# A change to a kernel

A Trainium2 kernel in raw Bass. Each change is traced through the code before it is run; then its result is given, and at the end why.

## The inputs

From the reference program:

~~~python
kernel_name = 'mk_adj_preln_d2_adj_512_3db684'
~~~

The reference program's inputs, by name, type and shape:

~~~text
x: float32 [4096, 512]
adj: float32 [4096, 4096]
L0_gnn_W: float32 [8, 512, 64]
L0_gnn_a_origin: float32 [8, 64]
L0_gnn_a_dst: float32 [8, 64]
L1_gnn_Wks: float32 [8, 512, 64]
L1_gnn_Wqs: float32 [8, 512, 64]
L1_gnn_Wvs: float32 [8, 512, 64]
L1_gnn_Wo: float32 [8, 64, 512]
~~~

## The kernel

This version passes the check below. Parts that the changes do not touch are left out, as marked.

~~~python
import concourse.bass as bass
from concourse import mybir
from contextlib import ExitStack
F32 = mybir.dt.float32
BF16 = mybir.dt.bfloat16
FP16 = mybir.dt.float16
FP8 = mybir.dt.float8e4
U8 = mybir.dt.uint8
U16 = mybir.dt.uint16
ALU = mybir.AluOpType
ACT = mybir.ActivationFunctionType
AX = mybir.AxisListType
RMAX = bass.bass_isa.ReduceOp.max
P = 128
N = 4096
D = 512
H = 8
HD = D // H
NT = N // P
FC = D // P
PAIRS = H // 2
BLK = 512
NB = N // BLK
TB = BLK // P
CH = 4
# ... lines 26 to 29 left out
NARROW = 9.0
MX_TOP = 32768.0
E_TOP = 16384.0
HEADROOM1 = 60.0
W_TOP = 64.0
EDGE = 2.0
EDGE_BYTE = 64
# ... lines 37 to 42 stand in the diff
SHARED = [k for k in range(N // P) if k not in OWN]
BLOCKED = -2.0 ** 120
KB = 1024
def graph_layers(nc, x, adj, w0, a_dst, wk, wq, wv, wo, out):
    ctx = ExitStack()
    with ctx:
        def sb(name, shape, dt):
            return ctx.enter_context(nc.sbuf_tensor(name, shape, dt))
        def sem(name):
            return ctx.enter_context(nc.semaphore(name))
        adjt_dram = nc.dram_tensor("adjt_dram", [NT, P, N], U8, kind="Internal").ap()
        x1_dram = nc.dram_tensor("x1_dram", [N, D], F32, kind="Internal").ap()
        w_dram = nc.dram_tensor("w_dram", [4, P, 2 * FC * D], FP16, kind="Internal").ap()
        q_dram = nc.dram_tensor("q_dram", [NB, PAIRS, P, 2 * BLK], FP16, kind="Internal").ap()
        nodes = sb("nodes", [P, NT, D], F32)
        wide = sb("wide", [P, 96 * KB // 4], F32)
# ... lines 59 to 71 stand in the diff
        expt = part(work, 39 * KB, KB, F32).rearrange("p (t h) -> p t h", t=NT)
        esplit = part(work, 40 * KB, 3 * KB // 2, BF16).rearrange("p (t s h) -> p t s h", t=NT, s=3)
        esplit_pair = part(work, 40 * KB, 3 * KB // 2, FP16).rearrange("p (t s h) -> p t s h", t=NT, s=3)
        erest = part(work, 42 * KB, KB, F32).rearrange("p (t h) -> p t h", t=NT)
        adjf = part(work, 0, 16 * KB, F32).rearrange("p (c n) -> p c n", c=CH)
        edges = part(work, 16 * KB, 4 * KB, BF16).rearrange("p (b n) -> p b n", b=2)
        packed = part(work, 20 * KB, 4 * KB, U16).rearrange("p (s n) -> p s n", s=HALVES)
        turned = part(work, 24 * KB, 12 * KB, U16).rearrange("p (b g n) -> p b g n", b=AB, g=NT // 2)
        turned_bytes = part(work, 24 * KB, 12 * KB, U8).rearrange("p (b n) -> p b n", b=AB)
        adjt_bytes = part(work, 24 * KB, 12 * KB, U8).rearrange("p (b g n w) -> p b g n w", b=AB, g=NT // 2, w=2)
        adjt = part(work, 24 * KB, 12 * KB, FP8).rearrange("p (b g n w) -> p b g n w", b=AB, g=NT // 2, w=2)
        xt = part(work, 36 * KB, 4 * KB, F32).rearrange("p (b n) -> p b n", b=2)
        att0 = part(work, 42 * KB, 2 * KB, F32)
        halves = part(work, 0, 8 * KB, FP16).rearrange("p (j s n) -> p j s n", j=TB, s=2)
        wq_sb = part(work, 24 * KB, 8 * KB, FP16).rearrange("p (s c n) -> p s c n", s=2, c=FC)
        wk_sb = part(work, 8 * KB, 8 * KB, FP16).rearrange("p (s c n) -> p s c n", s=2, c=FC)
        wv_sb = part(work, 16 * KB, 8 * KB, FP16).rearrange("p (s c n) -> p s c n", s=2, c=FC)
        wo_sb = part(work, 24 * KB, 8 * KB, FP16).rearrange("p (s c n) -> p s c n", s=2, c=FC)
        hd = part(work, 32 * KB, 4 * KB, F32).rearrange("p (b n) -> p b n", b=2)
        keys = part(wide, 0, 64 * KB, FP16).rearrange("p (s r n) -> p s r n", s=2, r=PAIRS)
        htd = part(wide, 64 * KB, 16 * KB, FP16).rearrange("p (b s c n) -> p b s c n", b=2, s=2, c=FC)
        qst = part(wide, 80 * KB, 8 * KB, FP16).rearrange("p (r s n) -> p r s n", r=PAIRS, s=2)
        sq = part(wide, 88 * KB, 2 * KB, BF16).rearrange("p (b n) -> p b n", b=2)
        norm_max = part(wide, 90 * KB, 4 * NB * 8, F32)
        mask_all = part(wide, 64 * KB, 16 * KB, U8).rearrange("p (t k n) -> p t k n", t=TB, k=NT)
        mask = part(wide, 64 * KB, 16 * KB, U8).rearrange("p (t g n w) -> p t g n w", t=TB, g=NT // 2, w=2)
        qs = [part(wide, at * KB, 2 * KB, FP16).rearrange("p (s n) -> p s n", s=2) for at in (92, 94, 80, 82)]
# ... lines 99 to 101 left out
        prob = part(work, 0, PB * 4 * KB, F32).rearrange("p (b h n) -> p b h n", b=PB, h=2)
        mask_float = part(wide, 64 * KB, 16 * KB, FP8).rearrange("p (t g n w) -> p t g n w", t=TB, g=NT // 2, w=2)
        pool_sum = part(work, 16 * KB, 4 * KB, F32).rearrange("p (h n) -> p h n", h=2)
        own_sum = part(work, 20 * KB, 4 * KB, F32).rearrange("p (h n) -> p h n", h=2)
        xo = part(work, 40 * KB, 4 * KB, F32).rearrange("p (b n) -> p b n", b=2)
        ot = part(work, 32 * KB, 8 * KB, F32).rearrange("p (r n) -> p r n", r=PAIRS)
        ot_pair = part(work, 32 * KB, 8 * KB, FP16).rearrange("p (r s n) -> p r s n", r=PAIRS, s=2)
        identf = sb("identf", [P, P], F32)
        identb = sb("identb", [P, P], BF16)
        headones = sb("headones", [P, P], BF16)
        onesf = sb("onesf", [P, P], F32)
        loops = sb("loops", [P, P], U8)
        blocker = part(work, 44 * KB, 256, BF16)
        vscale = part(work, 44 * KB + 256, 128, F32)
# ... lines 116 to 120 left out
        rstd = sb("rstd", [P, NT], F32)
        nmr = sb("nmr", [P, NT], F32)
        small = sb("small", [P, 60], F32)
        ext = sb("ext", [P, 2 * H + 1], F32)
        ext_all = sb("ext_all", [P, 2 * H + 1], F32)
        mabs = sb("mabs", [P, NT], F32)
        wide_range = sb("wide_range", [P, 1], mybir.dt.int32)
        eps_c, room_c = small[:, 0:1], small[:, 1:2]
# ... lines 129 to 134 stand in the diff
        s_prod, s_root, alpha, neg_shift = (small[:, k:k + 1] for k in (44, 45, 46, 47))
        bank = [ctx.enter_context(nc.psum_tensor(f"bank{i}", [P, BLK], F32)) for i in range(6, 8)]
# ... lines 137 to 142 stand in the diff
        x_in = [sem(f"x_in{g}") for g in range(2 * AHEAD + 1)]
# ... lines 144 to 150 stand in the diff
        ext_done, ext_all_done = sem("ext_done"), sem("ext_all_done")
        tsub_done, exp_done = sem("tsub_done"), sem("exp_done")
        e_zero = sem("e_zero")
        e_hi, e_rest, e_mid, e_low = (sem(n) for n in ("e_hi", "e_rest", "e_mid", "e_low"))
        b_val, b_hi, b_rest, b_mid, b_low = (sem(n) for n in ("b_val", "b_hi", "b_rest", "b_mid", "b_low"))
        adj_in = [sem(f"adj_in{c}") for c in range(CH)]
# ... lines 157 to 165 left out
        w_in, w_out = sem("w_in"), sem("w_out")
        w_abs, w_max, w_inv, w_scale, w_scaled, w_hi, w_lo = (sem(n) for n in ("w_abs", "w_max", "w_inv", "w_scale", "w_scaled", "w_hi", "w_lo"))
# ... lines 168 to 186 left out
        CONSTS = 8 + len(OWN)
        PRODUCTS = [(a, b, c) for c in range(FC) for a, b in ((0, 0), (0, 1), (1, 0))]
# ... lines 189 to 201 left out
        after = {20: 0, 22: 1, 26: 2, 28: 3}
# ... lines 203 to 219 left out
        TURN_AT = {(NB - 3, 0): (0, 0), (NB - 3, 3): (0, 1), (NB - 2, 2): (1, 0), (NB - 1, 0): (1, 1), (NB - 1, 3): (2, 0)}
        def settled(engine):
            engine.sem_inc(waits_passed, 1)
        block = ctx.enter_context(nc.Block())
        @block.sync
        def _(sp):
            for r in range(PAIRS):
                sp.sem_inc(q_out[r], 16)
            for g in range(NB):
                sp.dma_start(nodes[:, g * TB:(g + 1) * TB, :].rearrange("p (a b) d -> p a b d", b=2),
                             x[g * BLK:(g + 1) * BLK, :].rearrange("(a p b) d -> p a b d", p=P, b=2)).then_inc(x_in[min(g, 2 * AHEAD)], 16)
                if g == 0:
                    for c in range(FC):
                        sp.dma_start(w0_sb[:, c, :].rearrange("p (h d) -> p h d", h=H),
                                     w0[:, c * P:(c + 1) * P, :].rearrange("h p d -> p h d")).then_inc(w0_in, 16)
                    sp.dma_start(adst, a_dst.rearrange("(o h) d -> o (h d)", o=1).broadcast_to([P, D])).then_inc(adst_in, 16)
            for m, w in enumerate((wq, wk, wv, wo)):
                for c in range(FC):
                    if m == 3:
                        sp.dma_start(wf[:, m, c * D:(c + 1) * D], wo[2 * c:2 * c + 2, :, :].rearrange("h d n -> (h d) n")).then_inc(w_in, 16)
                        continue
                    sp.dma_start(wf[:, m, c * D:(c + 1) * D].rearrange("p (h d) -> p h d", h=H),
# ... lines 242 to 253 left out
                sp.wait_ge(looped, n + 1)
                sp.dma_start(adjt_dram[n, :, :], turned_bytes[:, n % AB, :]).then_inc(adjt_out[n % AB], 16)
            def store_x1(t):
                sp.wait_ge(c_x1, 2 + t + 1)
                sp.dma_start(x1_dram[t * P:(t + 1) * P, :], nodes[:, t, :]).then_inc(x1_out if t < EARLY else x1_last_out, 16)
            for c in range(CH):
# ... lines 260 to 266 stand in the diff
                load_adj(1, c)
            store_split(2)
            store_split(3)
            for n in range(2, AB + 1):
                for c in range(CH):
                    load_adj(n, c)
            load_x(0)
            load_x(1)
            def load_split(dst, m, s):
                sp.dma_start(dst.rearrange("p s c n -> p (s c n)"), w_dram[m, :, :]).then_inc(s, 16)
            def load_projections():
                sp.wait_ge(w_out, 16 * 4)
# ... lines 279 to 311 left out
            def load_q(qb, r):
                sp.wait_ge(s_ready, STEPS * qb + NT * (r + 1))
                settled(sp)
                sp.dma_start(qs[r].rearrange("p s n -> p (s n)"),
                             q_dram[bass.ds(qb, 1), r, :, :].rearrange("o p n -> (o p) n")).then_inc(q_in[r], 16)
# ... lines 317 to 350 left out
            def load_x1(qb, r):
                sp.wait_ge(out_stored[r % 2], 16 * (2 * qb + r // 2 + 1))
                settled(sp)
                sp.dma_start(xo[:, r % 2, :], x1_dram[bass.ds(qb * BLK + r * P, P), :]).then_inc(xo_in[r % 2], 16)
            def store_out(qb, r):
                sp.wait_ge(out_ready, TB * qb + r + 1)
                settled(sp)
                sp.dma_start(out_rows[bass.ds(qb * (TB // 2) + r // 2, 1), r % 2, :, :].rearrange("o p d -> (o p) d"), xo[:, r % 2, :]).then_inc(out_stored[r % 2], 16)
# ... lines 359 to 367 left out
            for b in range(2):
                sp.sem_inc(out_stored[b], 16)
# ... lines 370 to 386 left out
        def _(pool):
            nc.gpsimd.memset(identf[:, :], 0.0).then_inc(zeroed, 1)
            nc.gpsimd.memset(identb[:, :], 0.0).then_inc(zeroed, 1)
            nc.gpsimd.memset(onesf[:, :], 1.0).then_inc(consts_ready, 1)
            nc.gpsimd.memset(eps_c, EPS).then_inc(consts_ready, 1)
            nc.gpsimd.memset(esplit[:, :, 2, :], 0.0).then_inc(e_zero, 1)
            nc.gpsimd.memset(vscale[:, :], 1.0).then_inc(zeroed, 1)
            pool.wait_ge(zeroed, 3)
            for kt in OWN:
                nc.gpsimd.memset(vscale[:, kt:kt + 1], float(EDGE_BYTE)).then_inc(consts_ready, 1)
# ... lines 397 to 407 stand in the diff
            def low_rows(g):
                for j in range(TB):
                    t = g * TB + j
                    pool.wait_ge(d_h, t + 1)
                    pool.wait_ge(d_h_hi, t + 1)
                    settled(pool)
                    nc.gpsimd.tensor_tensor(halves[:, j, 1, :], hd[:, j % 2, :], halves[:, j, 0, :], ALU.subtract).then_inc(d_h_lo, 1)
            def squares(g):
                for idx in range(8):
# ... lines 417 to 419 left out
                    nc.gpsimd.tensor_tensor(sq[:, idx % 2, :], high, high, ALU.mult).then_inc(d_sq, 1)
            pool.sem_inc(d_sq, 4)
            pool.sem_inc(d_h_lo, 2)
            low_rows(0)
            with pool.Fori(0, NB - 1) as g:
# ... lines 425 to 427 left out
            pool.sem_inc(pool_added, POOL_ADDS)
# ... lines 429 to 440 left out
                            nc.gpsimd.tensor_tensor(pool_sum, pool_sum, prob[:, shared_place(k) % PB, :, :], ALU.add).then_inc(pool_added, 1)
        @block.scalar
        def _(act):
            act.wait_ge(consts_ready, CONSTS)
            act.sem_inc(a_mx, 2)
            def std_a(g):
# ... lines 447 to 466 stand in the diff
                            act.wait_ge(w_scale, 1)
# ... lines 468 to 479 stand in the diff
                if n >= AB:
                    act.wait_ge(c_mm, 2 + n - AB + 1)
# ... lines 482 to 498 stand in the diff
            act.wait_ge(w_out, 16 * 4)
            act.wait_ge(b_flag, 1)
            is_wide = act.value_load(wide_range[0:1, 0:1], min_val=0, max_val=1)
            with act.If(is_wide > 0):
                nc.scalar.activation(esplit[:, :, 0, :], expt, ACT.Copy, scale=E_TOP).then_inc(e_hi, 1)
                act.wait_ge(e_rest, 1)
                nc.scalar.copy(esplit[:, :, 1, :], erest).then_inc(e_mid, 1)
                for g in range(len(GROUPS) + 1):
                    if g < len(GROUPS):
                        a, b = GROUPS[g]
                        act.wait_ge(b_val, g + 1)
                        nc.scalar.copy(emx[:, a:b, 0, :], nodes[:, a:b, :]).then_inc(b_hi, 1)
                    if g == 1:
                        turn(2, 1)
                    if g >= 1:
                        a, b = GROUPS[g - 1]
                        act.wait_ge(b_rest, g)
                        nc.scalar.copy(emx[:, a:b, 1, :], nodes[:, a:b, :]).then_inc(b_mid, 1)
            with act.Else():
                nc.scalar.activation(esplit_pair[:, :, 0, :], expt, ACT.Copy, scale=E_TOP).then_inc(e_hi, 1)
                for g, (a, b) in enumerate(GROUPS):
                    act.wait_ge(b_val, g + 1)
                    nc.scalar.copy(emx_pair[:, a:b, 0, :], nodes[:, a:b, :]).then_inc(b_hi, 1)
                    if g == 1:
                        turn(2, 1)
# ... lines 524 to 527 left out
            nc.scalar.activation(std[:, 0:EARLY], mv[:, 0:EARLY, 1], ACT.Sqrt, bias=eps_c).then_inc(std_done, 1)
            act.sem_inc(d_vout, 2)
            def norm_tile(t, j):
                row = nodes[:, bass.ds(t, 1), :].rearrange("p o d -> p (o d)")
                nc.scalar.activation(halves[:, j, 0, :], row, ACT.Relu, bias=nmr[:, bass.ds(t, 1)], scale=rstd[:, bass.ds(t, 1)]).then_inc(d_h_hi, 1)
                act.wait_ge(d_h_lo, t + 1)
                settled(act)
                nc.scalar.activation(hd[:, j % 2, :], row, ACT.Relu, bias=nmr[:, bass.ds(t, 1)], scale=rstd[:, bass.ds(t, 1)]).then_inc(d_h, 1)
            act.wait_ge(nmr_done, NB + 1)
# ... lines 537 to 542 left out
            nc.scalar.activation(std[:, EARLY:NT], mv[:, EARLY:NT, 1], ACT.Sqrt, bias=eps_c).then_inc(std_done, 1)
            act.wait_ge(x1_out, 16 * EARLY)
            act.wait_ge(nmr_done, NB + 2)
            def project(g, last):
                for j in range(TB):
# ... lines 548 to 550 left out
                    nc.scalar.activation(nodes[:, bass.ds(t, 1), :].rearrange("p o d -> p (o d)"), bank[2 + j % 2], ACT.Copy,
                                         scale=vscale[:, bass.ds(t, 1)]).then_inc(d_vout, 1)
                    if not last:
                        norm_tile(t + TB, j)
                for idx in range(8):
# ... lines 556 to 560 left out
                    nc.scalar.copy(projected(g, idx, 0), bank[4 + idx % 2]).then_inc(d_hi, 1)
# ... lines 562 to 567 left out
            nc.scalar.activation(small[:, 57:58], eps_c, ACT.Exp).then_inc(exp_there, 1)
            act.wait_ge(d_shift, 1)
            act.sem_inc(o_copied, 1)
            def copy_attention(qb, r, first=False):
# ... lines 572 to 574 left out
                nc.scalar.copy(ot[:, r, :], bank[6]).then_inc(o_copied, 1)
            def attention_high(qb, r):
                act.wait_ge(divided, PAIRS * qb + r + 1)
                nc.scalar.copy(ot_pair[:, r, 0, :], bank[7]).then_inc(ot_high, 1)
            def flip(qb, kt):
                act.wait_ge(mask_in[kt // KC], 16 * (qb + 1))
                nc.scalar.activation(mask[:, :, kt // 2, :, kt % 2], mask[:, :, kt // 2, :, kt % 2], ACT.Copy, bias=float(EDGE_BYTE), scale=-1.0).then_inc(flipped, 1)
            def exps(qb, first):
                for at, (kind, k) in enumerate(ring):
# ... lines 584 to 589 left out
                    if k % NT in OWN:
# ... lines 591 to 594 left out
                        nc.scalar.activation(own_prob[place % OB], sc, ACT.Exp, bias=neg_shift, scale=alpha).then_inc(own_exp, 1)
                    nc.scalar.activation(sc, sc, ACT.Exp, bias=neg_shift, scale=alpha).then_inc(s_exp, 1)
# ... lines 597 to 608 left out
            nc.scalar.copy(last_values, bank[6]).then_inc(o_copied, 1)
            for j in range(TB):
                cols = slice(j * P, (j + 1) * P)
                act.wait_ge(last_divided, j + 1)
                nc.scalar.copy(ot_pair[:, PAIRS - 1, 0, cols], last_values[:, cols]).then_inc(last_high, 1)
        @block.vector
        def _(dve):
# ... lines 616 to 622 stand in the diff
            def stats_a(g):
                for j in range(TB):
                    t = g * TB + j
                    nc.vector.bn_stats(stats[:, j, :], nodes[:, bass.ds(t, 1), :].rearrange("p o d -> p (o d)")).then_inc(stats_done, 1)
                for j in range(TB):
                    t = g * TB + j
                    dve.wait_ge(stats_done, t + 1)
                    settled(dve)
                    nc.vector.bn_aggr(mva[:, j, :], stats[:, j, :]).then_inc(mva_done, 1)
                dve.wait_ge(mva_done, TB * (g + 1))
                nc.vector.tensor_copy(mv[:, bass.ds(g * TB, TB), :], mva[:, :, :]).then_inc(aggr_done, TB)
            def factors_a(g):
                cols = bass.ds(g * TB, TB)
                dve.wait_ge(std_done, g + 1)
                settled(dve)
                nc.vector.reciprocal(rstd[:, cols], std[:, cols]).then_inc(rstd_done, 1)
                dve.wait_ge(rstd_done, g + 1)
# ... lines 640 to 649 stand in the diff
                                        adst, ALU.mult).then_inc(a_prod, 1)
                nc.vector.tensor_reduce(mabs[:, bass.ds(t, 1)], nodes[:, bass.ds(t, 1), :].rearrange("p o d -> p (o d)"),
                                        AX.X, ALU.max, apply_absolute_value=True).then_inc(a_mabs, 1)
                dve.wait_ge(a_prod, t + 1)
                nc.vector.tensor_reduce(tall[:, bass.ds(t, 1), :].rearrange("p o h -> p (o h)"),
                                        prod[:, j % 2, :].rearrange("p (h d) -> p h d", h=H), AX.X, ALU.add).then_inc(a_t, 1)
            def block_a(g, more_stats, more, weights=(), at=None):
                if more_stats:
# ... lines 658 to 665 stand in the diff
                                                apply_absolute_value=True).then_inc(w_abs, 1)
                    logits_a(t, j)
                    if j == 0 and more_stats:
                        factors_a(g + AHEAD)
                    if (at, j) in PACK_AT:
                        i = PACK_AT[at, j]
                        edges_of(i // CH, i % CH)
                        if i:
                            pack((i - 1) // CH, (i - 1) % CH)
            def edges_of(n, c):
# ... lines 676 to 678 left out
                nc.vector.tensor_scalar(edges[:, c % 2, :], adjf[:, c, :], 0.0, float(EDGE_BYTE), ALU.is_gt, ALU.mult).then_inc(c_cast, 1)
            def pack(n, c):
                h, at = c // (CH // HALVES), c % (CH // HALVES)
                if n and at == 0:
# ... lines 683 to 685 left out
                nc.vector.scalar_tensor_tensor(out=packed[:, h, at * (CW // 2):(at + 1) * (CW // 2)], in0=pairs[:, :, 1], scalar=256.0,
                                               in1=pairs[:, :, 0], op0=ALU.mult, op1=ALU.add).then_inc(c_pack, 1)
            def pack_tile(n):
                for c in range(CH):
                    edges_of(n, c)
                    if c:
                        pack(n, c - 1)
                pack(n, CH - 1)
            for g in range(AHEAD):
                dve.wait_ge(x_in[g], 16)
# ... lines 696 to 703 stand in the diff
                block_a(g, True, True)
            dve.wait_ge(x_in[2 * AHEAD], 16 * (NB - 2 * AHEAD))
            dve.wait_ge(w_in, 16 * 4 * FC)
            block_a(AHEAD, True, True, (0, 1))
            block_a(AHEAD + 1, True, True, (2, 3))
            dve.wait_ge(w_max, 1)
            nc.vector.tensor_scalar(wmax_all, wmax_all, 1e-12, None, ALU.max).then_inc(w_inv, 1)
            dve.wait_ge(w_inv, 1)
            nc.vector.reciprocal(wscale, wmax_all).then_inc(w_inv, 1)
            dve.wait_ge(w_inv, 2)
            nc.vector.tensor_scalar(wscale, wscale, W_TOP, None, ALU.mult).then_inc(w_scale, 1)
            nc.vector.scalar_tensor_tensor(out=out_over, in0=wmax_all[:, 2:3], scalar=1.0 / (W_TOP * W_TOP),
                                           in1=wmax_all[:, 3:4], op0=ALU.mult, op1=ALU.mult).then_inc(w_inv, 1)
            for g in range(AHEAD + 2, NB):
                block_a(g, g < NB - AHEAD, g < NB - 1, (), g)
            def norm_factors(n, a, b):
                dve.wait_ge(std_done, n)
                nc.vector.reciprocal(rstd[:, a:b], std[:, a:b]).then_inc(rstd_done, 1)
                dve.wait_ge(rstd_done, n)
                nc.vector.scalar_tensor_tensor(out=nmr[:, a:b], in0=mv[:, a:b, 0], scalar=-1.0, in1=rstd[:, a:b],
                                               op0=ALU.mult, op1=ALU.mult).then_inc(nmr_done, 1)
# ... lines 725 to 727 left out
            nc.vector.tensor_reduce(ext[:, 0:H], t_by_head, AX.X, ALU.max).then_inc(ext_done, 1)
            nc.vector.tensor_reduce(ext[:, H:2 * H], t_by_head, AX.X, ALU.min, negate=True).then_inc(ext_done, 1)
            nc.vector.tensor_reduce(ext[:, 2 * H:2 * H + 1], mabs[:, :], AX.X, ALU.max).then_inc(ext_done, 1)
            edges_of(2, CH - 1)
            dve.wait_ge(ext_all_done, 1)
            nc.vector.tensor_tensor(tall, tall, ext_all[:, 0:H].rearrange("p (o h) -> p o h", o=1).broadcast_to([P, NT, H]),
                                    ALU.subtract).then_inc(b_seq, 1)
            nc.vector.tensor_tensor(range8, ext_all[:, 0:H], ext_all[:, H:2 * H], ALU.add).then_inc(b_seq, 1)
            dve.wait_ge(b_seq, 2)
            nc.vector.tensor_reduce(t_range, range8, AX.X, ALU.max).then_inc(b_seq, 1)
            dve.wait_ge(b_seq, 3)
            nc.vector.tensor_scalar(room_c, t_range, NARROW, HEADROOM0, ALU.is_gt, ALU.mult).then_inc(tsub_done, 1)
            nc.vector.tensor_scalar(wide_range[:, :], t_range, NARROW, None, ALU.is_gt).then_inc(b_flag, 1)
            nc.vector.tensor_scalar(mx_over, ext_all[:, 2 * H:2 * H + 1], 1e-24, 1.0 / MX_TOP, ALU.max, ALU.mult).then_inc(b_seq, 1)
            dve.wait_ge(b_seq, 4)
            nc.vector.reciprocal(mx_scale, mx_over).then_inc(b_seq, 1)
            dve.wait_ge(b_seq, 5)
            nc.vector.tensor_scalar(mx_over, mx_over, E_TOP, None, ALU.mult).then_inc(b_seq, 1)
            def weigh(g):
# ... lines 747 to 749 left out
                nc.vector.scalar_tensor_tensor(out=v, in0=v, scalar=mx_scale, in1=e, op0=ALU.mult, op1=ALU.mult).then_inc(b_val, 1)
            def rest(g, high, out, done):
                a, b = GROUPS[g]
                nc.vector.tensor_tensor(out[:, a:b, :], nodes[:, a:b, :], high[:, a:b, 0, :], ALU.subtract).then_inc(done, 1)
            dve.wait_ge(b_seq, 6)
            dve.wait_ge(w_out, 16 * 4)
            dve.wait_ge(b_flag, 1)
            is_wide = dve.value_load(wide_range[0:1, 0:1], min_val=0, max_val=1)
            with dve.If(is_wide > 0):
# ... lines 759 to 762 left out
                nc.vector.scalar_tensor_tensor(out=erest, in0=expt, scalar=E_TOP, in1=esplit[:, :, 0, :],
                                               op0=ALU.mult, op1=ALU.subtract).then_inc(e_rest, 1)
                for g in range(len(GROUPS) + 1):
                    if g == 1:
                        dve.wait_ge(e_mid, 1)
                        dve.wait_ge(e_zero, 1)
                        nc.vector.tensor_tensor(esplit[:, :, 2, :], erest, esplit[:, :, 1, :], ALU.subtract).then_inc(e_low, 1)
# ... lines 770 to 773 left out
                    if g >= 1:
                        a, b = GROUPS[g - 1]
                        dve.wait_ge(b_mid, g)
                        nc.vector.tensor_tensor(emx[:, a:b, 2, :], nodes[:, a:b, :], emx[:, a:b, 1, :], ALU.subtract).then_inc(b_low, 1)
            with dve.Else():
# ... lines 779 to 781 left out
                nc.vector.scalar_tensor_tensor(out=esplit_pair[:, :, 1, :], in0=expt, scalar=E_TOP, in1=esplit_pair[:, :, 0, :],
                                               op0=ALU.mult, op1=ALU.subtract).then_inc(e_low, 1)
# ... lines 784 to 790 left out
            dve.wait_ge(consts_ready, CONSTS)
            nc.vector.tensor_scalar(blocker[:, :], identb[:, :], BLOCKED, None, ALU.mult).then_inc(blocker_ready, 1)
# ... lines 793 to 872 left out
            def add_own(qb, k, sc):
                pair = PAIRS * qb + k // NT
                if k % NT == OWN[0]:
                    dve.wait_ge(den_done, pair + 1)
                    nc.vector.tensor_scalar(own_sum, sc, float(EDGE_BYTE), None, ALU.mult).then_inc(p_masked, 1)
                else:
                    dve.wait_ge(p_masked, STEPS * (qb + 1) + own_tile(own_place(k) - 1) + 1)
                    nc.vector.scalar_tensor_tensor(out=own_sum, in0=sc, scalar=float(EDGE_BYTE), in1=own_sum,
                                                   op0=ALU.mult, op1=ALU.add).then_inc(p_masked, 1)
# ... lines 882 to 885 left out
            def invert(qb, r, j):
# ... lines 887 to 889 left out
                nc.vector.reciprocal(part_of, part_of).then_inc(rden_done, 1)
            def divide(qb, r):
                dve.wait_ge(rden_done, TB * (PAIRS * qb + r + 1))
                dve.wait_ge(o_copied, 1 + PAIRS * qb + r + 1)
                nc.vector.tensor_tensor(bank[7], ot[:, r, :], bank[7], ALU.mult).then_inc(divided, 1)
            def attention_low(qb, r):
                dve.wait_ge(ot_high, PAIRS * qb + r + 1)
                nc.vector.tensor_tensor(ot_pair[:, r, 1, :], bank[7], ot_pair[:, r, 0, :], ALU.subtract).then_inc(ot_done, 1)
            def add_x1(qb, r, src):
                dve.wait_ge(wo_done, TB * qb + r + 1)
                dve.wait_ge(xo_in[r % 2], 16 * (2 * qb + r // 2 + 1))
                nc.vector.scalar_tensor_tensor(out=xo[:, r % 2, :], in0=src, scalar=out_over, in1=xo[:, r % 2, :],
                                               op0=ALU.mult, op1=ALU.add).then_inc(out_ready, 1)
            def masks(qb, first):
                for at, (kind, k) in enumerate(ring):
# ... lines 905 to 914 left out
                    else:
# ... lines 916 to 920 left out
                        nc.vector.tensor_tensor(prob[:, place % PB, :, :].rearrange("p h (t n) -> p h t n", t=TB),
                                                score[at % SB][:, :, :].rearrange("p h (t n) -> p h t n", t=TB),
                                                mask[:, :, kt // 2, :, kt % 2].unsqueeze(1).broadcast_to([P, 2, TB, P]), ALU.mult).then_inc(p_masked, 1)
# ... lines 924 to 936 left out
            def divide_last(j):
# ... lines 938 to 940 left out
                nc.vector.tensor_tensor(last_values[:, cols], last_values[:, cols], bank[7][:, cols], ALU.mult).then_inc(last_divided, 1)
            def low_last(j):
                cols = slice(j * P, (j + 1) * P)
                dve.wait_ge(last_high, j + 1)
                nc.vector.tensor_tensor(ot_pair[:, PAIRS - 1, 1, cols], last_values[:, cols], ot_pair[:, PAIRS - 1, 0, cols],
                                        ALU.subtract).then_inc(last_low, 1)
            def add_x1_last(r):
# ... lines 948 to 953 left out
                nc.vector.scalar_tensor_tensor(out=rows, in0=score[r // 2][:, r % 2, :], scalar=out_over, in1=rows,
                                               op0=ALU.mult, op1=ALU.add).then_inc(out_ready, 1)
# ... lines 956 to 958 left out
                    low_last(j - 1)
                divide_last(j)
            add_x1_last(0)
            low_last(TB - 1)
            for r in range(1, TB):
                add_x1_last(r)
# ... lines 965 to 999 stand in the diff
                for s in range(parts):
                    nc.tensor.matmul(bank[u], w, emx_parts[:, k, s, :], start=first and s == 0, stop=last_k and s == parts - 1)
                return nc.tensor.matmul(bank[AB + u][:, 0:3 * H], w, e_parts[:, k, :, :].rearrange("p s h -> p (s h)"),
                                        start=first, stop=last_k)
            def turned_there(t, h):
                pe.wait_ge(turned_in[t % AB][h], 16 * (t // AB + 1))
            def attend_three(*how):
# ... lines 1007 to 1010 left out
                for g, (a, b) in enumerate(GROUPS + [(NT, NT)]):
                    if g < len(GROUPS):
                        pe.wait_ge(b_low, g + 1)
                    for t in range(AB):
# ... lines 1015 to 1019 left out
                        for k in keys_now:
                            if k % (NT // HALVES) == 0:
                                turned_there(t, k // (NT // HALVES))
                            last = gather(t, k, k == 0, k == NT - 1, *how)
                            if k == t // 2 * 2 + 1:
                                last.then_inc(c_first, 1)
                            if k == NT - 1:
                                last.then_inc(c_mm, 1)
            UNDER = range(64 // 3, 72 // 3)
            def attend(t, *how):
# ... lines 1030 to 1036 left out
                for n, k in enumerate(order):
                    last = gather(t, k, n == 0, n == NT - 1, *how)
                    if n == 1:
                        last.then_inc(c_first, 1)
                    if t == NT - 1 and n == 1 + len(UNDER):
                        last.then_inc(c_early, 1)
                last.then_inc(c_mm, 1)
# ... lines 1044 to 1053 left out
            def norm(g, idx):
                pe.wait_ge(d_sq, 4 + g * 8 + idx + 1)
                pe.wait_ge(d_nmax, g * 8 + idx + 1)
                nc.tensor.matmul(bank[6 + idx % 2], headones[:, :], sq[:, idx % 2, :], start=True, stop=True).then_inc(d_nrm, 1)
            def project(g, u, i, first_block, last_block):
# ... lines 1059 to 1061 left out
                for j in range(TB):
                    t = g * TB + j
                    pe.wait_ge(d_vout, t + 1)
                    for n, (hs, ws, c) in enumerate(PRODUCTS):
                        last = nc.tensor.matmul(bank[2 + j % 2], htd[:, u, hs, c, j * P:(j + 1) * P], wv_sb[:, ws, c, :],
                                                start=n == 0, stop=n == len(PRODUCTS) - 1)
                    last.then_inc(d_v, 1)
# ... lines 1069 to 1072 left out
                for idx in range(8):
# ... lines 1074 to 1078 left out
                    for n, (ws, hs, c) in enumerate(PRODUCTS):
                        last = nc.tensor.matmul(bank[4 + idx % 2], w[:, ws, c, pair * P:(pair + 1) * P], htd[:, u, hs, c, :],
                                                start=n == 0, stop=n == len(PRODUCTS) - 1)
                    last.then_inc(d_qk, 1)
# ... lines 1083 to 1101 left out
            def scores(qb, k, buf):
# ... lines 1103 to 1105 left out
                for n, (ks, s) in enumerate(((0, 0), (0, 1), (1, 0))):
                    for e in range(2):
                        rows = slice(e * HD, (e + 1) * HD)
                        last = nc.tensor.matmul(score[buf][:, e, :], keys[rows, ks, r, kt * P:(kt + 1) * P],
# ... lines 1110 to 1112 left out
            def block_out(qb, k, buf):
# ... lines 1114 to 1117 left out
                for e in range(2):
                    for f in range(2):
                        cols = slice(f * HD, (f + 1) * HD)
                        last = nc.tensor.matmul(score[buf][cols, e, :], blocker[:, cols], mask_float[:, :, kt // 2, :, kt % 2], start=False, stop=True)
                last.then_inc(s_ready, 1)
            def output(qb, r, buf):
                pe.wait_ge(ot_done, 1 + PAIRS * (qb + 1))
                for n, (os, ws, c) in enumerate(PRODUCTS):
                    last = nc.tensor.matmul(score[buf][:, 0, :], ot_pair[:, c, os, r * P:(r + 1) * P], wo_sb[:, ws, c, :],
                                            start=n == 0, stop=n == len(PRODUCTS) - 1)
                last.then_inc(wo_done, 1)
            def values(qb, k):
# ... lines 1130 to 1139 left out
                for e in range(2):
                    last = nc.tensor.matmul(bank[6][e * HD:(e + 1) * HD, :],
# ... lines 1142 to 1144 left out
            def denominators(qb, r):
                pe.wait_ge(ot_done, PAIRS * qb + r + 1)
                pe.wait_ge(sums_joined, 1 + PAIRS * qb + r + 1)
                for e in range(2):
                    last = nc.tensor.matmul(bank[7][e * HD:(e + 1) * HD, :], onesf[:, 0:HD], own_sum[:, e, :], start=True, stop=True)
# ... lines 1150 to 1195 left out
            def output_last(r, pairs):
                products = [p for p in PRODUCTS if p[2] in pairs]
                for n, (os, ws, c) in enumerate(products):
                    last = nc.tensor.matmul(score[r // 2][:, r % 2, :], ot_pair[:, c, os, r * P:(r + 1) * P], wo_sb[:, ws, c, :],
                                            start=n == 0 and c == 0, stop=n == len(products) - 1 and c == PAIRS - 1)
                return last
            def denominators_last(sums, first):
                for e in range(2):
                    last = nc.tensor.matmul(bank[7][e * HD:(e + 1) * HD, :], onesf[:, 0:HD], sums[:, e, :], start=first, stop=not first)
# ... lines 1205 to 1235 left out
~~~

## The check

Each version is built for the chip and then run in the instruction-level simulator with its race detector on. The run must end, and the outputs must be finite and agree with the reference within bounds. A version can fail by a data race, a semaphore race, a deadlock, NaN or inf, wrong values, a read of memory that it has not written, or a refusal by the build. The simulator fills memory that was never written with NaN and refuses most reads of bytes that still belong to an earlier tile. The race detector takes semaphore waits and drains, with what follows from them, as order. Queue order serves between TensorE's matmuls and transposes, except in the row-tile case below; on another engine it does not order a compute instruction's write after an earlier compute instruction's read, whatever the distance. It also counts as data races, when nothing orders them, two engines on one PSUM bank and 32-partition quadrant, reads included; two matmuls from different row tiles of one tiling mode into one bank and quadrant; and two Pool instructions in which different Q7 cores both read or both write the same 16 partitions, the cores being counted from each operand's start partition. A wait on an engine's compute instruction covers its earlier compute instructions. Most reads of SBUF or PSUM bytes last written under another tensor's name are refused, padding included.

## Change 1, to the kernel above

~~~diff
--- before.py
+++ after.py
@@ -37,6 +37,7 @@
 AB = 3
 HALVES = 2
 SB = 3
+ROWS = 8
 PB = 4
 OB = 2
 OWN = (5, 9, 11, 15, 17, 19, 25, 29, 31)
@@ -59,13 +60,15 @@
         work = sb("work", [P, 45568 // 4], F32)
         def part(region, at, nbytes, dt):
             return region[:, at // 4:(at + nbytes) // 4].bitcast(dt)
-        hta = part(wide, 0, 4 * KB, F32).rearrange("p (b c n) -> p b c n", b=2, c=FC)
-        ha = part(wide, 4 * KB, 8 * KB, F32).rearrange("p (b n) -> p b n", b=TB)
-        w0_sb = part(wide, 12 * KB, 8 * KB, F32).rearrange("p (c n) -> p c n", c=FC)
-        adst = part(wide, 20 * KB, 2 * KB, F32)
-        prod = part(wide, 22 * KB, 4 * KB, F32).rearrange("p (b n) -> p b n", b=2)
+        halves_a = part(wide, 0, 16 * KB, FP16).rearrange("p (b s n) -> p b s n", b=ROWS, s=2)
+        w0_sb = part(wide, 16 * KB, 8 * KB, F32).rearrange("p (c n) -> p c n", c=FC)
+        adst = part(wide, 24 * KB, 2 * KB, F32)
         wf = part(wide, 28 * KB, 32 * KB, F32).rearrange("p (m n) -> p m n", m=4)
-        wsplit = part(wide, 60 * KB, 32 * KB, FP16).rearrange("p (m s n) -> p m s n", m=4, s=2)
+        wsplit = [part(wide, at * KB, 8 * KB, FP16).rearrange("p (s n) -> p s n", s=2) for at in (60, 28, 36, 44)]
+        hta = part(wide, 68 * KB, 16 * KB, FP16).rearrange("p (b s c n) -> p b s c n", b=ROWS, s=2, c=FC)
+        w0_split = part(wide, 84 * KB, 8 * KB, FP16).rearrange("p (s c n) -> p s c n", s=2, c=FC)
+        prod = part(wide, 92 * KB, 4 * KB, F32).rearrange("p (b n) -> p b n", b=2)
+        ha = [part(work, at * KB, 2 * KB, F32) for at in (36, 42)]
         emx = part(wide, 0, 96 * KB, BF16).rearrange("p (t s n) -> p t s n", t=NT, s=3)
         emx_pair = part(wide, 0, 96 * KB, FP16).rearrange("p (t s n) -> p t s n", t=NT, s=3)
         tall = part(work, 38 * KB, KB, F32).rearrange("p (t h) -> p t h", t=NT)
@@ -129,6 +132,7 @@
         mx_scale, mx_over, t_range = small[:, 2:3], small[:, 3:4], small[:, 4:5]
         range8 = small[:, 10:18]
         den8, rden8 = small[:, 18:26], small[:, 26:34]
+        w0_max, w0_over, w0_scale, w0_top = small[:, 5:7], small[:, 7:8], small[:, 8:9], small[:, 9:10]
         wmax, wmax_all, wscale, out_over = small[:, 34:38], small[:, 48:52], small[:, 52:56], small[:, 56:57]
         nm2_two, nm2_max = ext[0:2, 0:2], ext[0:2, 2:3]
         nm2, nm2_all = small[:, 40:42], small[:, 42:44]
@@ -137,6 +141,7 @@
         score = [ctx.enter_context(nc.psum_tensor(f"score{i}", [P, 2, BLK], F32)) for i in range(SB)]
         bank = [sc[:, e, :] for sc in score for e in range(2)] + [b[:, :] for b in bank]
         AHEAD = 2
+        NORMED = 6
         EARLY = NT - TB
         consts_ready, waits_passed = sem("consts_ready"), sem("waits_passed")
         zeroed = sem("zeroed")
@@ -144,7 +149,9 @@
         w0_in, adst_in = sem("w0_in"), sem("adst_in")
         stats_done, aggr_done = sem("stats_done"), sem("aggr_done")
         std_done, rstd_done, nmr_done = sem("std_done"), sem("rstd_done"), sem("nmr_done")
-        a_h, a_tr, a_ht, a_mm, a_mx = sem("a_h"), sem("a_tr"), sem("a_ht"), sem("a_mm"), sem("a_mx")
+        a_h, a_h_lo, a_mm, a_mx = sem("a_h"), sem("a_h_lo"), sem("a_mm"), sem("a_mx")
+        row_in = [sem(f"row_in{b}") for b in range(NORMED)]
+        w0_seq, w0_sent, w0_hi, w0_lo = sem("w0_seq"), sem("w0_sent"), sem("w0_hi"), sem("w0_lo")
         mva_done = sem("mva_done")
         a_prod, a_t = sem("a_prod"), sem("a_t")
         a_mabs, b_seq, b_flag = sem("a_mabs"), sem("b_seq"), sem("b_flag")
@@ -260,7 +267,7 @@
                 load_adj(0, c)
             def store_split(m):
                 sp.wait_ge(w_lo, m + 1)
-                sp.dma_start(w_dram[m, :, :], wsplit[:, m, :, :].rearrange("p s n -> p (s n)")).then_inc(w_out, 16)
+                sp.dma_start(w_dram[m, :, :], wsplit[m].rearrange("p s n -> p (s n)")).then_inc(w_out, 16)
             store_split(0)
             store_split(1)
             for c in range(CH):
@@ -397,11 +404,17 @@
             for m in (identf, identb):
                 nc.gpsimd.affine_select(out=m[:, :], in_=m[:, :], compare_op=ALU.not_equal, fill=1.0, base=0,
                                         pattern=[[-1, P]], channel_multiplier=1).then_inc(consts_ready, 1)
-            pool.wait_ge(w_abs, 4)
-            nc.gpsimd.partition_all_reduce(wmax_all, wmax, P, RMAX).then_inc(w_max, 1)
-            for m in range(4):
-                pool.wait_ge(w_hi, m + 1)
-                nc.gpsimd.tensor_tensor(wsplit[:, m, 1, :], wf[:, m, :], wsplit[:, m, 0, :], ALU.subtract).then_inc(w_lo, 1)
+            pool.sem_inc(a_h_lo, 2)
+            for t in range(NT):
+                pool.wait_ge(a_h, 2 * t + 2)
+                nc.gpsimd.tensor_tensor(halves_a[:, t % ROWS, 1, :], ha[t % 2], halves_a[:, t % ROWS, 0, :], ALU.subtract).then_inc(a_h_lo, 1)
+                if t == TB * (AHEAD + 2) + NORMED:
+                    pool.wait_ge(w_abs, 4)
+                    nc.gpsimd.partition_all_reduce(wmax_all, wmax, P, RMAX).then_inc(w_max, 1)
+                m = (t - TB * (AHEAD + 2) - NORMED - 1) // 2
+                if t > TB * (AHEAD + 2) + NORMED and t % 2 and m < 4:
+                    pool.wait_ge(w_hi, m + 1)
+                    nc.gpsimd.tensor_tensor(wsplit[m][:, 1, :], wf[:, m, :], wsplit[m][:, 0, :], ALU.subtract).then_inc(w_lo, 1)
             pool.wait_ge(ext_done, 3)
             nc.gpsimd.partition_all_reduce(ext_all[:, :], ext[:, :], P, RMAX).then_inc(ext_all_done, 1)
             nc.gpsimd.tensor_tensor(small[:, 58:59], eps_c, eps_c, ALU.mult).then_inc(pool_back, 1)
@@ -447,20 +460,38 @@
                 act.wait_ge(aggr_done, TB * (g + 1))
                 settled(act)
                 nc.scalar.activation(std[:, bass.ds(g * TB, TB)], mv[:, bass.ds(g * TB, TB), 1], ACT.Sqrt, bias=eps_c).then_inc(std_done, 1)
-            def norm_a(g, j):
-                t = g * TB + j
-                if j == 0:
-                    act.wait_ge(nmr_done, g + 1)
-                act.wait_ge(a_tr, t + 1)
-                nc.scalar.activation(ha[:, j, :], nodes[:, bass.ds(t, 1), :].rearrange("p o d -> p (o d)"), ACT.Relu,
-                                     bias=nmr[:, bass.ds(t, 1)], scale=rstd[:, bass.ds(t, 1)]).then_inc(a_h, 1)
-            def block_a(g, more_stats, more, weights=(), at=None):
-                if more_stats:
+            def norm_a(t):
+                if t % TB == 0:
+                    act.wait_ge(nmr_done, t // TB + 1)
+                if t >= ROWS:
+                    act.wait_ge(row_in[(t - ROWS) % NORMED], 16 * ((t - ROWS) // NORMED + 1))
+                nc.scalar.activation(halves_a[:, t % ROWS, 0, :], nodes[:, t, :], ACT.Relu,
+                                     bias=nmr[:, t:t + 1], scale=rstd[:, t:t + 1]).then_inc(a_h, 1)
+                act.wait_ge(a_h_lo, t + 1)
+                nc.scalar.activation(ha[t % 2], nodes[:, t, :], ACT.Relu,
+                                     bias=nmr[:, t:t + 1], scale=rstd[:, t:t + 1]).then_inc(a_h, 1)
+            def turn_row(t):
+                act.wait_ge(a_h_lo, 2 + t + 1)
+                if t >= ROWS:
+                    act.wait_ge(a_mm, 2 + t - ROWS + 1)
+                nc.scalar.dma_start(hta[:, t % ROWS, :, :, :].rearrange("p s c n -> p (s c) n"),
+                                    halves_a[:, t % ROWS, :, :].rearrange("p s n -> p (s n)"), transpose=True).then_inc(row_in[t % NORMED], 16)
+            def split_w0():
+                act.wait_ge(w0_seq, 6)
+                for c in range(FC):
+                    nc.scalar.activation(w0_sb[:, c, :], w0_sb[:, c, :], ACT.Copy, scale=w0_scale).then_inc(w0_hi, 1)
+                for c in range(FC):
+                    act.wait_ge(w0_hi, c + 1)
+                    nc.scalar.copy(w0_split[:, 0, c, :], w0_sb[:, c, :]).then_inc(w0_hi, 1)
+            def block_a(g, weights=()):
+                if g + AHEAD < NB:
                     std_a(g + AHEAD)
                 for j in range(TB):
                     t = g * TB + j
-                    if more:
-                        norm_a(g + 1, j)
+                    if t + NORMED < NT:
+                        norm_a(t + NORMED)
+                    if t + NORMED - 1 < NT:
+                        turn_row(t + NORMED - 1)
                     if weights:
                         m = weights[j // 2]
                         if j % 2 == 0:
@@ -468,12 +499,13 @@
                             nc.scalar.activation(wf[:, m, :], wf[:, m, :], ACT.Copy, scale=wscale[:, m:m + 1]).then_inc(w_scaled, 1)
                         else:
                             act.wait_ge(w_scaled, m + 1)
-                            nc.scalar.copy(wsplit[:, m, 0, :], wf[:, m, :]).then_inc(w_hi, 1)
+                            if m:
+                                act.wait_ge(w_lo, m)
+                            nc.scalar.copy(wsplit[m][:, 0, :], wf[:, m, :]).then_inc(w_hi, 1)
                     act.wait_ge(a_mm, 2 + t + 1)
-                    settled(act)
-                    nc.scalar.copy(nodes[:, bass.ds(t, 1), :].rearrange("p o d -> p (o d)"), bank[2 + j % 2]).then_inc(a_mx, 1)
-                    if (at, j) in TURN_AT:
-                        turn(*TURN_AT[at, j])
+                    nc.scalar.activation(nodes[:, t, :], bank[2 + j % 2], ACT.Copy, scale=w0_over).then_inc(a_mx, 1)
+                    if (g, j) in TURN_AT:
+                        turn(*TURN_AT[g, j])
             def turn(n, h):
                 b = n % AB
                 act.wait_ge(c_pack, CH * n + CH // HALVES * (h + 1))
@@ -482,17 +514,20 @@
                     act.wait_ge(adjt_out[b], 16 * (n // AB))
                 per = NT // 2 // HALVES
                 nc.scalar.dma_start(turned[:, b, h * per:(h + 1) * per, :], packed[:, h, :], transpose=True).then_inc(turned_in[b][h], 16)
-            for g in range(AHEAD):
-                std_a(g)
-                if g == 0:
-                    for j in range(TB):
-                        norm_a(0, j)
-            with act.Fori(0, AHEAD + 2) as g:
-                block_a(g, True, True)
-            block_a(AHEAD + 2, True, True, (0, 1), AHEAD + 2)
-            block_a(AHEAD + 3, True, True, (2, 3), AHEAD + 3)
-            block_a(NB - 2, False, True, (), NB - 2)
-            block_a(NB - 1, False, False, (), NB - 1)
+            std_a(0)
+            for t in range(TB):
+                norm_a(t)
+                if t:
+                    turn_row(t - 1)
+            turn_row(TB - 1)
+            split_w0()
+            std_a(1)
+            for t in range(TB, NORMED):
+                norm_a(t)
+                if t > TB:
+                    turn_row(t - 1)
+            for g in range(NB):
+                block_a(g, {AHEAD + 2: (0, 1), AHEAD + 3: (2, 3)}.get(g, ()))
             act.wait_ge(tsub_done, 1)
             nc.scalar.activation(expt, tall, ACT.Exp, bias=room_c).then_inc(exp_done, 1)
             act.wait_ge(exp_done, 1)
@@ -616,7 +651,6 @@
             for e in range(2):
                 for f in range(2):
                     nc.vector.memset(headones[e * HD:(e + 1) * HD, f * HD:(f + 1) * HD], float(e == f)).then_inc(consts_ready, 1)
-            dve.sem_inc(a_ht, 2)
             dve.sem_inc(c_cast, CH)
             dve.sem_inc(c_acc, 2)
             dve.sem_inc(c_x1, 2)
@@ -640,10 +674,25 @@
                 settled(dve)
                 nc.vector.scalar_tensor_tensor(out=nmr[:, cols], in0=mv[:, cols, 0], scalar=-1.0, in1=rstd[:, cols],
                                                op0=ALU.mult, op1=ALU.mult).then_inc(nmr_done, 1)
-            def copy_ha(t, j):
-                dve.wait_ge(a_tr, TB + t + 1)
-                dve.wait_ge(a_mm, t + 1)
-                nc.vector.tensor_copy(hta[:, j % 2, :, :], bank[j % 2].rearrange("p (c n) -> p c n", c=FC)).then_inc(a_ht, 1)
+            def factor_w0():
+                dve.wait_ge(w0_in, 16 * FC)
+                nc.vector.tensor_reduce(w0_max, w0_sb.rearrange("p (k c) n -> p k (c n)", k=2), AX.X, ALU.max,
+                                        apply_absolute_value=True).then_inc(w0_seq, 1)
+                dve.wait_ge(w0_sent, 1)
+                nc.vector.tensor_reduce(nm2_max, bank[7][0:2, 0:P], AX.X, ALU.max).then_inc(w0_seq, 1)
+                dve.wait_ge(consts_ready, CONSTS)
+                dve.wait_ge(w0_seq, 2)
+                nc.vector.tensor_scalar(nm2_two, identf[0:2, 0:2], nm2_max, None, ALU.mult).then_inc(w0_seq, 1)
+                dve.wait_ge(w0_sent, 2)
+                nc.vector.tensor_reduce(w0_top, bank[7][:, P:P + 2], AX.X, ALU.max).then_inc(w0_seq, 1)
+                dve.wait_ge(w0_seq, 4)
+                nc.vector.tensor_scalar(w0_over, w0_top, 1e-12, 1.0 / W_TOP, ALU.max, ALU.mult).then_inc(w0_seq, 1)
+                dve.wait_ge(w0_seq, 5)
+                nc.vector.reciprocal(w0_scale, w0_over).then_inc(w0_seq, 1)
+            def low_w0():
+                for c in range(FC):
+                    dve.wait_ge(w0_hi, FC + c + 1)
+                    nc.vector.tensor_tensor(w0_split[:, 1, c, :], w0_sb[:, c, :], w0_split[:, 0, c, :], ALU.subtract).then_inc(w0_lo, 1)
             def logits_a(t, j):
                 dve.wait_ge(a_mx, 2 + t + 1)
                 nc.vector.tensor_tensor(prod[:, j % 2, :], nodes[:, bass.ds(t, 1), :].rearrange("p o d -> p (o d)"),
@@ -658,8 +707,6 @@
                     stats_a(g + AHEAD)
                 for j in range(TB):
                     t = g * TB + j
-                    if more or j < 2:
-                        copy_ha(t + 2, j)
                     if j >= 2 and weights:
                         m = weights[j - 2]
                         nc.vector.tensor_reduce(wmax[:, m:m + 1], wf[:, m, :], AX.X, ALU.max,
@@ -696,8 +743,8 @@
                 stats_a(g)
                 factors_a(g)
                 if g == 0:
-                    copy_ha(0, 0)
-                    copy_ha(1, 1)
+                    factor_w0()
+                    low_w0()
             dve.wait_ge(adst_in, 16)
             for g in range(AHEAD):
                 dve.wait_ge(x_in[g + AHEAD], 16)
@@ -965,35 +1012,25 @@
         @block.tensor
         def _(pe):
             pe.wait_ge(consts_ready, CONSTS)
-            pe.sem_inc(a_tr, TB)
             pe.sem_inc(a_mm, 2)
             pe.sem_inc(c_mm, 2)
             pe.sem_inc(d_v, 2)
             pe.sem_inc(d_qk, 2)
             pe.sem_inc(d_nrm, 2)
             pe.sem_inc(s_ready, STEPS)
-            def transpose_a(t, j):
-                pe.wait_ge(a_h, t + 1)
-                pe.wait_ge(a_ht, t + 1)
-                for c in range(FC):
-                    last = nc.tensor.transpose(bank[j % 2][:, c * P:(c + 1) * P], ha[:, j % TB, c * P:(c + 1) * P], identf[:, :])
-                last.then_inc(a_tr, 1)
-            def block_a(g, more):
-                for j in range(TB):
-                    t = g * TB + j
-                    if more or j < 2:
-                        transpose_a(t + 2, j + 2)
-                    pe.wait_ge(a_ht, 2 + t + 1)
-                    pe.wait_ge(a_mx, t + 1)
-                    for c in range(FC):
-                        last = nc.tensor.matmul(bank[2 + j % 2], hta[:, j % 2, c, :], w0_sb[:, c, :], start=c == 0, stop=c == FC - 1)
-                    last.then_inc(a_mm, 1)
-            transpose_a(0, 0)
-            transpose_a(1, 1)
-            pe.wait_ge(w0_in, 16 * FC)
-            with pe.Fori(0, NB - 1) as g:
-                block_a(g, True)
-            block_a(NB - 1, False)
+            pe.wait_ge(w0_seq, 1)
+            nc.tensor.transpose(bank[7][0:2, 0:P], w0_max, identf[:, :]).then_inc(w0_sent, 1)
+            pe.wait_ge(w0_seq, 3)
+            nc.tensor.matmul(bank[7][:, P:P + 2], onesf[0:2, :], nm2_two, start=True, stop=True).then_inc(w0_sent, 1)
+            for t in range(NT):
+                pe.wait_ge(row_in[t % NORMED], 16 * (t // NORMED + 1))
+                pe.wait_ge(a_mx, t + 1)
+                for n, (hs, ws, c) in enumerate(PRODUCTS):
+                    if t == 0:
+                        pe.wait_ge(w0_lo, c + 1)
+                    last = nc.tensor.matmul(bank[2 + t % 2], hta[:, t % ROWS, hs, c, :], w0_split[:, ws, c, :],
+                                            start=n == 0, stop=n == len(PRODUCTS) - 1)
+                last.then_inc(a_mm, 1)
             def gather(t, k, first, last_k, emx_parts, e_parts, parts):
                 u = t % AB
                 w = adjt[:, u, k // 2, :, k % 2]
~~~

### Trace

1. The hunks in order.
- Constant `ROWS = 8` is added.
- Layout of `wide`: `halves_a` 0–16 KB, `w0_sb` 16–24, `adst` 24–26, `wf` 28–60, `wsplit[0]` 60–68, `wsplit[1..3]` at 28, 36, 44, `hta` 68–84, `w0_split` 84–92, `prod` 92–96. `ha` moves to `work` at 36 and 42 KB.
- `small` columns 5 to 9 become `w0_max`, `w0_over`, `w0_scale`, `w0_top`.
- `NORMED = 6`. New semaphores `a_h_lo`, `row_in[6]`, `w0_seq`, `w0_sent`, `w0_hi`, `w0_lo`; `a_tr`, `a_ht` go.
- SP: `store_split` uses the list.
- Pool: a loop over 32 tiles makes the low halves, with the weight maximum and low weight halves placed inside it.
- ACT: `norm_a`, `turn_row`, `split_w0`; `block_a` unrolled and pipelined six tiles ahead.
- DVE: `copy_ha` goes, `factor_w0` and `low_w0` come.
- PE: transposes go; 12 fp16 products per tile into banks 2 and 3; bank 7 serves the `w0` maximum.

2. Sizes. One `halves_a` row is 2·512·2 B = 2 KB, eight make 16 KB. One `hta` row is 2·4·128·2 B = 2 KB, eight make 16 KB. `w0_split` is 8 KB. `wide` ends at exactly 96 KB, and no live views overlap except `wsplit[1..3]` over `wf[0..2]`.

3. Does `wsplit[m]` overwrite `wf[m-1]` too early? `if m: act.wait_ge(w_lo, m)` precedes the copy, and `w_lo` reaches m only when Pool has finished reading `wf[m-1]`. That closes it. The low half is written by Pool itself after `w_hi`.

4. The `w0` maximum. `w0_max` is [128, 2]; its transpose is [2, 128] in bank 7 rows 0–1. DVE reduces it to `ext[0:2, 2:3]`, scales `identf[0:2, 0:2]` into `ext[0:2, 0:2]`, and PE multiplies `onesf[0:2, :]` by it into columns 128–129. Each handover is waited for: `w0_seq` 1, `w0_sent` 1, `w0_seq` 3, `w0_sent` 2. `first_mm` on the second matmul clears bits, not data, as the PSUM page of the Trainium skill states, and DVE had read the first result already. Counts reach 6, which `split_w0` awaits. Closed.

5. Startup. ACT runs `norm_a(0..3)`; `norm_a(2)` needs `a_h_lo` ≥ 3, that is the initial 2 plus Pool tile 0, which needs `a_h` ≥ 2. `turn_row(3)` needs 6, met by Pool tile 3. `split_w0` needs DVE's `factor_w0`, which stands after `factors_a(0)`. `std_a(1)` needs `aggr_done` ≥ 8, given by `stats_a(1)` after `low_w0`, whose `w0_hi` ACT has issued by then. Startup runs through.

6. Are the `row_in` semaphores shared by two DMAs in flight? At step t ACT issues `turn_row(t + 5)` on `row_in[(t + 5) % 6]`, last used by row t−1. ACT has passed `a_mm` ≥ 2 + t at the end of step t−1, and PE waited for row t−1's DMA before that product. So the earlier DMA is complete. `norm_a(t + 6)` waits for row t−2, complete likewise. The row slots `t % ROWS` are guarded by `row_in` and by `a_mm` ≥ 2 + t − 8 + 1. Closed. All transposes here are issued from ACT, one stream.

7. `ha` against `xt` at 36 KB: the printed SP order puts `load_x(0)` after `load_adj(3, c)`; the wait lines inside are left out, so nothing is claimed from them.

8. Middle trip, ordinary group g = 1, t = 4..7. `std_a(3)` waits `aggr_done` ≥ 16; DVE's `block_a(1)` begins with `stats_a(3)`, after `logits_a(3)`, which needs only ACT step 3. At step 6 `norm_a(12)` waits `nmr_done` ≥ 4, from `factors_a(3)` after `logits_a(4)`. This closes.

9. Trip with the weights: does Pool's new place for `w_max` close a cycle? Pool's condition is `t == TB * (AHEAD + 2) + NORMED`, with TB = 4, AHEAD = 2: t = 22. Before it, Pool executes `pool.wait_ge(a_h, 2 * t + 2)`, that is `a_h` ≥ 46. Only then come `pool.wait_ge(w_abs, 4)` and the reduce that increments `w_max`.

10. Who raises `a_h` to 46? `norm_a(t)` gives two increments, so 46 needs `norm_a(22)` complete. In `block_a` the call is `norm_a(t + NORMED)`, so it stands at step t = 16, the first step of `block_a(4)`. By the end of step 15, `norm_a(21)` is done and `a_h` is 44.

11. `block_a(4)` on ACT begins with `if g + AHEAD < NB: std_a(g + AHEAD)`: 6 < 8, so `std_a(6)` runs first. It executes `act.wait_ge(aggr_done, TB * (g + 1))`, that is `aggr_done` ≥ 28.

12. Who raises `aggr_done` to 28? `stats_a` adds TB per group. DVE runs `stats_a(0)` and `stats_a(1)`, then `block_a(0)` to `block_a(3)` with `stats_a(2)` to `stats_a(5)`: 6·4 = 24. The next is `stats_a(6)`, at the head of DVE's `block_a(4)` in `for g in range(AHEAD + 2, NB)`. Ahead of that loop stands `dve.wait_ge(w_max, 1)`. No printed initial increment feeds `aggr_done`; DVE's `sem_inc` lines name `c_cast`, `c_acc`, `c_x1`.

13. The cycle: ACT waits for `aggr_done` 28 from DVE; DVE waits for `w_max` from Pool; Pool waits for `a_h` 46 from ACT, behind ACT's wait. Could another instruction satisfy one of the three? `w_max` has one producer, the reduce at t = 22. `a_h` comes only from `norm_a`. ACT's queue is in order and its wait precedes `norm_a(22)`. Nothing breaks the cycle. In the earlier version Pool's reduce needed only `w_abs`, so `w_max` came without ACT.

14. Remaining places. Had that passed, Pool's t = 23, 25, 27, 29 slots serve m = 0..3, and ACT's `w_lo` ≥ 1 at step 19 would be met by t = 23. PE's products use `w0_lo` ≥ c + 1 at t = 0, with `PRODUCTS` ordered by c, so both halves of column c are there. No earlier fault shows.

15. Ranking: no race was found in the first sixteen tiles, and the wait cycle at tile 22 holds on every schedule, since it follows from program order alone. The forecast is that the kernel stops, with ACT at `std_a(6)`, DVE at `w_max` and Pool at `a_h` 46.

Verdict before the run: it deadlocks (chance of passing: 3 in 100).

### Result

The version deadlocked.

~~~text
DeadlockException: Deadlock detected!
simulate(): machine quiescent with 49 timeline(s) still parked — deadlock:
  core 0 I-1011: parked on SemWait { wait: SyncWait { sync_type: semaphore, id: 115, ant_name: Some("a_h"), wait_mode: sem_ge_imm, wait_value: Some(46), wait_reg: None }, receive_overhead_ns: 35 }
  core 0 I-13856: parked on SemWait { wait: SyncWait { sync_type: semaphore, id: 118, ant_name: Some("a_mx"), wait_mode: sem_ge_imm, wait_value: Some(19), wait_reg: None }, receive_overhead_ns: 29 }
[cut]
~~~

## Trying a fix

Step 13 found this cycle. The first line, `a_h` at 46, is Pool's wait before the reduce at t = 22. The second, `a_mx` at 19, is PE needing tile 16's copy behind ACT's `std_a(6)`. The message is cut after these. The reduce must need at most 44.

~~~diff
--- before.py
+++ after.py
@@ -409,5 +409,5 @@
                 pool.wait_ge(a_h, 2 * t + 2)
                 nc.gpsimd.tensor_tensor(halves_a[:, t % ROWS, 1, :], ha[t % 2], halves_a[:, t % ROWS, 0, :], ALU.subtract).then_inc(a_h_lo, 1)
-                if t == TB * (AHEAD + 2) + NORMED:
+                if t == TB * (AHEAD + 2) + NORMED - 1:
                     pool.wait_ge(w_abs, 4)
                     nc.gpsimd.partition_all_reduce(wmax_all, wmax, P, RMAX).then_inc(w_max, 1)
~~~

At t = 21 Pool needs `a_h` 44, which ACT gives at step 15, ahead of `std_a(6)`. `w_abs` 4 needs logits only up to tile 14, and Pool has then already released `a_h_lo` 24. The low weight halves stay at t = 23 to 29, each `w_hi` arriving no later than needed. The remaining risk is a race or a value fault in the later tiles or the left-out lines, which the deadlock hid. Chance of passing: 82 in 100.

The patched version passed the check.

The run confirms that the reduce at t = 21 removes the deadlock and that no fault shows behind it under the check; the patched version was not run on a chip. The patch cures the fault. It keeps every part of the change, and only puts the reduce one tile earlier. Calling `std_a(g + AHEAD)` after the group's first `norm_a` would be another place to mend, but no run tested it.

## Why change 1 failed

The rule comes from the code: each engine runs its queue in order, so an increment placed behind a blocked wait cannot release that wait, even through other engines. Before the change, Pool's reduce waited only for `w_abs`, not for a later `norm_a`.

A chip would hang too: the cycle uses only semaphores, and the Trainium skill's page "Debugging Trainium Hangs" lists unsatisfiable waits as a cause of hangs.

The trace in hindsight. The forecast was right. Steps 9 to 13 decided it, with the right three engines and the right counts.

One aside in step 13 is false: "so `w_max` came without ACT". The fourth `w_abs` increment follows `logits_a(14)`, which waits for `a_mx` ≥ 17, so ACT through step 14 was needed; what was not needed was `norm_a(22)`.

Step 7 concerned left-out lines and rightly claimed nothing. The patched version keeps the `ha` placement, the shared `row_in` semaphores and the `w0` chain, so under the check those doubts settle as well.

To carry over. When a reduce or other one-off instruction is moved into a pipelined loop on one engine, compute the count its iteration waits for and check that the producer's lookahead issues that count before its own next wait on whatever the moved instruction releases, directly or through other engines. Here one tile too late closed a three-engine cycle.
